# A change to a kernel

A Trainium2 kernel in raw Bass. Each change is traced through the code before it is run; then its result is given, and at the end why.

## The inputs

From the reference program:

~~~python
kernel_name = 'mk_decoder_postln_d1_seqx_r8_d5aff5'
~~~

The reference program's inputs, by name, type and shape:

~~~text
x: float32 [64, 64, 256]
ctx_2048: float32 [64, 64, 256]
mask_1xSxS2_ff0: float32 [1, 64, 64]
L0_attn_qkv: float32 [256, 768]
L0_attn_o_proj: float32 [256, 256]
L0_attn_gamma: float32 [256]
L0_attn_beta: float32 [256]
L0_xattn_Wq: float32 [256, 2048]
L0_xattn_bq: float32 [2048]
L0_xattn_Wk: float32 [256, 512]
L0_xattn_bk: float32 [512]
L0_xattn_Wv: float32 [256, 512]
L0_xattn_bv: float32 [512]
L0_xattn_Wo: float32 [2048, 256]
L0_xattn_qn_w: float32 [128]
L0_xattn_kn_w: float32 [128]
L0_ffn_gate_w: float32 [64, 256]
L0_ffn_gu_w: float32 [64, 128, 256]
L0_ffn_dp_w: float32 [64, 256, 64]
L0_ffn_sh_gate_w: float32 [64, 256]
L0_ffn_sh_up_w: float32 [64, 256]
L0_ffn_sh_down_w: float32 [256, 64]
L0_ffn_sh_gate1_w: float32 [1, 256]
~~~

## The kernel

This version passes the check below. Parts that the changes do not touch are left out, as marked.

~~~python
from collections import namedtuple
from contextlib import ExitStack
import concourse.bass as bass
from concourse import mybir
F32 = mybir.dt.float32
F32R = mybir.dt.float32r
BF16 = mybir.dt.bfloat16
I32 = mybir.dt.int32
U32 = mybir.dt.uint32
ALU = mybir.AluOpType
ACT = mybir.ActivationFunctionType
AX = mybir.AxisListType
P = 128
B, S, D = 64, 64, 256
C = D // P
N = B * S
TILES = N // P
HEADS, KV, HD = 16, 4, 128
PAIRS = HEADS // 2
QW, KW = HEADS * HD, KV * HD
# ... lines 21 to 48 left out
HI, LO = 0, 1
PASSES = ((HI, HI), (LO, HI), (HI, LO))
def decoder(nc, x, ctx, mask, qkv, o_proj, gamma, beta, wq, bq, wk, bk, wv, bv, wo, qn_w, kn_w, router, gate_up,
# ... lines 52 to 62 left out
    count = kept.enter_context(nc.sbuf_tensor("count", [P, EXPERTS], F32))
# ... lines 64 to 74 left out
    attention = {name: nc.alloc_semaphore(name) for name in ATTENTION_SIGNALS}
    attention_phase(nc, attention, x, ctx, mask, qkv, o_proj, gamma, beta, wq, bq, wk, bk, wv, bv, wo, qn_w, kn_w,
                    router, x1_d, slot_d, row_d, meta_d, place_d, first_d, bound_d, count, jump, gate_up, down, gu, dp,
                    places, rows, slot_of, weights, scattered, xrow)
    nc.clear_and_free_semaphores(list(attention.values()))
    nc.all_engine_barrier()
    expert = {name: nc.alloc_semaphore(name) for name in EXPERT_SIGNALS}
    combine = {name: nc.alloc_semaphore(name) for name in COMBINE_SIGNALS}
    expert_phase(nc, expert, combine, out, slot_d, row_d, meta_d, y_d, shared_d, place_d, first_d, bound_d, count, jump, w8, gu, dp,
                 places, rows, slot_of, weights, scattered, down)
    kept.close()
Tile = namedtuple("Tile", "n slot uses")
def wait_alone(eng, signal, count, held):
    eng.wait_ge(signal, count)
# ... lines 89 to 100 stand in the diff
qt_copied scored cross_masked cross_max cross_shifted cross_exp cross_sum cross_recip cross_probs cross_pt
cross_pt_copied cross_out ot_hi ot_lo cross_proj h2_done h2_stats h2_moments h2_var h2_rstd x2_normed x2_transposed
x2t_copied routed logits_copied top8 top_removed top_mask top_bias route_exp shared_exp route_kept route_sum
shared_plus route_recip shared_gate route_w
pool_held rows_cleared slots_cleared pages_cleared rows_numbered order_made tables_made
mid_step beyond_found beyond_moved moved
counted_up found row_found depth tables_out
token_named ranked placed counted slots_kept slots_sorted meta_stored row_stored0 row_stored1
""".split()
def attention_phase(nc, sig, x, ctx, mask, qkv, o_proj, gamma, beta, wq, bq, wk, bk, wv, bv, wo, qn_w, kn_w, router,
                    x1_d, slot_d, row_d, meta_d, place_d, first_d, bound_d, count, jump, gate_up, down, gu, dp,
                    places, rows, slot_of, weights, scattered, xrow):
    with ExitStack() as stack:
        def sb(name, shape, dt=F32):
# ... lines 115 to 123 stand in the diff
        bkv_b = sb("bkv_b", [P, 2 * KW])
        gamma_b = sb("gamma_b", [P, D])
        beta_b = sb("beta_b", [P, D])
        x_in = sb("x_in", [P, D])
# ... lines 128 to 136 stand in the diff
        k2 = sb("k2", [P, KV, HD])
        v2_new = sb("v2_new", [P, KW])
        k2s = sb("k2s", [P, KV, HD])
        with nc.sbuf_tensor("wo_stage", [P, HEADS * D], F32) as wo_stage:
            pass
        o2t = [sb(f"o2t{n}", [P, HEADS, P], F32R) for n in (HI, LO)]
        wo_w = [sb(f"wo_w{n}", [P, HEADS, D], F32R) for n in (HI, LO)]
        router_w = sb("router_w", [P, C, EXPERTS + 1])
        stage_b = sb("stage_b", [P, HEADS * D])
        mask_t = sb("mask_t", [P, S])
        causal = sb("causal", [P, P])
        identity = sb("identity", [P, P])
        minus_half = sb("minus_half", [P, HEADS])
        qn_c = sb("qn_c", [P, 1])
# ... lines 151 to 177 left out
        kv_stage = stage_b[:, 0:C * 2 * KW]
        qkv_stage = stage_b[:, C * 2 * KW:C * (2 * KW + 3 * D)]
# ... lines 180 to 191 left out
        x2t = sb("x2t", [P, C, P])
# ... lines 193 to 197 left out
        before = sb("before", [P, P], BF16)
# ... lines 199 to 216 left out
        sh_p = sb("sh_p", [P, 1])
        def bank(name, n):
            return stack.enter_context(nc.psum_tensor(name, [P, n, 512], F32))
        bank_a, bank_b, bank_c, bank_d, bank_e = bank("bank_a", 2), bank("bank_b", 1), bank("bank_c", 2), \
            bank("bank_d", 2), bank("bank_e", 1)
        bank_r = bank_e[:, 0, 0:D]
        turns = [bank_c[:, 0, :], bank_c[:, 1, :], bank_e[:, 0, :]]
        def split3(w):
            return w.rearrange("(c p) n -> p c n", p=P)
        def at(tile, stage, *which):
            if tile is not None:
                stage(tile.n, *which)
        def at_slot(tile, stage, *which):
            if tile is not None:
# ... lines 231 to 238 stand in the diff
        def pipeline(eng, step, until=TILES, ahead=None, middle=None):
            def peeled(i):
                step(*(Tile(i - k, (i - k) % 2, (i - k) // 2) if 0 <= i - k < TILES else None
                       for k in range(LAG + 1)))
            for i in range(FIRST):
                if ahead:
                    ahead(i)
                peeled(i)
            def looped(low, high):
                with eng.Fori(low // 2, high // 2) as two:
                    for j in range(2):
                        step(*(Tile(2 * two + (j - k), (j - k) % 2, two + (j - k) // 2) for k in range(LAG + 1)))
            if middle:
                looped(FIRST, MIDDLE + LAG)
# ... lines 253 to 260 left out
        def _(sp):
# ... lines 262 to 267 left out
            def load_x_residual(t):
                sp.wait_ge(sig["h1_done"], t)
# ... lines 270 to 273 left out
                sp.dma_start(x1_res[:, :], x1_d[bass.ts(t, P), :]).then_inc(sig["x1_res_loaded"], 16)
            def store_x1(t):
                sp.wait_ge(sig["x1_normed"], t + 1)
                sp.dma_start(x1_d[bass.ts(t, P), :], x1[:, :]).then_inc(sig["x1_stored"], 16)
            def store_row(tile):
                t, slot, uses = tile
                wait_alone(sp, sig["x2_normed"], t + 1, sig["sp_held"])
                wait_alone(sp, sig["token_named"], t + 1, sig["sp_held"])
                wait_alone(sp, sig["shared_gate"], t + 1, sig["sp_held"])
                sp.wait_ge(sig["slots_sorted"], t + 1)
                sp.dma_start(row_d[bass.ts(t, P), :], xrow[slot][:, :])\
                    .then_inc(sig[f"row_stored{slot}"], 16)
            def store_meta(t):
                wait_alone(sp, sig["slots_kept"], t + 1, sig["sp_held"])
# ... lines 288 to 295 stand in the diff
                own = dp[0:INNER, :].rearrange("p (g a h n) -> p g a h n", g=GROUPS, a=GROUP, h=2)
                for g in range(GROUPS):
                    for h in range(2):
                        sp.dma_start(own[:, g, :, h, :],
                                     down[g, h * INNER:(h + 1) * INNER, :].rearrange("p (a n) -> p a n", a=GROUP))\
                          .then_inc(weights["dp_in"], 16)
                sp.dma_start(dp[INNER:P, 8 * D:9 * D], down[GROUPS - 1, 0:INNER, 2 * D:3 * D])\
                  .then_inc(weights["dp_in"], 16)
            gate_up_groups = gu[:, 0:EPAIRS * 512].rearrange("p (g n) -> p g n", g=GROUPS)
            def load_gate_up(low, high):
                for g in range(low, high):
                    sp.dma_start(gate_up_groups[:, g, :], gate_up[g, :, :]).then_inc(weights["gu_in"], 16)
            def load_most_gate_up():
                sp.wait_ge(sig["q_transposed"], 2 * TILES)
# ... lines 310 to 315 left out
            def more(t):
                return t is not None and not (isinstance(t, int) and t + 1 >= TILES)
# ... lines 318 to 320 left out
            def clear(t):
                if isinstance(t, int) and t < FAR_FROM:
                    for first in range(*chunks.get(t, (0, 0)), 8):
                        sp.dma_start(regions[:, first:first + 8, :],
# ... lines 325 to 332 left out
            def step(a, b, c, d, e, f):
# ... lines 334 to 336 left out
                if c is not None and more(c.n):
                    load_ctx(c.n + 1)
                at(d, load_x1_residual)
                at(a, clear)
                at(b, store_x1)
                if c is not None and isinstance(c.n, int) and c.n == TILES - 1:
                    load_down()
                if d is not None and isinstance(d.n, int) and d.n == TILES - 1:
                    load_most_gate_up()
                if e is not None and isinstance(e.n, int) and e.n == TILES - 1:
                    load_last_gate_up()
                at_slot(e, store_row)
                at(e, store_meta)
            sp.dma_start(x_in[:, :], x[0:P, :]).then_inc(sig["x_loaded"], 16)
# ... lines 351 to 356 stand in the diff
            sp.dma_start(ctx_in[:, :, :], ctx[:, :, 0:P]).then_inc(sig["ctx_loaded"], 16)
            def ahead(i):
                if i == 1:
                    sp.dma_start(q_work[:, :].rearrange("p (c n) -> p c n", c=C), split3(wq))\
                      .then_inc(sig["wq_loaded"], 16)
                    sp.dma_start(wo_stage[:, :].rearrange("p (h n) -> p h n", h=HEADS),
                                 wo.rearrange("(h p) n -> p h n", p=P)).then_inc(sig["wo_loaded"], 16)
                    sp.wait_ge(sig["rows_cleared"], 3)
            pipeline(sp, step, TILES - 2, ahead, middle=all_pages_sent)
            def pass_tables():
                sp.wait_ge(sig["depth"], 21)
                sp.dma_start(first_d.rearrange("(p c) a -> p c a", p=P), whole_small[:, 0, :, :]).then_inc(sig["tables_out"], 16)
                sp.dma_start(bound_d.rearrange("k (p c) -> p k c", p=P), bounds[:, :, :])\
# ... lines 370 to 381 left out
        def _(pool):
# ... lines 383 to 387 left out
            nc.gpsimd.memset(p1t[:, :], 1.0).then_inc(sig["order_made"], 1)
# ... lines 389 to 394 left out
            for part in scan:
                nc.gpsimd.memset(part[:, 0:EXPERTS], 0.0).then_inc(sig["tables_made"], 1)
# ... lines 397 to 403 left out
            nc.gpsimd.affine_select(out=p1t[:, :], in_=p1t[:, :], compare_op=ALU.is_ge, fill=0.0,
                                    base=-1, pattern=[[1, P]], channel_multiplier=-1).then_inc(sig["order_made"], 1)
            pool.wait_ge(sig["order_made"], 2)
            nc.gpsimd.tensor_copy(before[:, :], p1t[:, :]).then_inc(sig["tables_made"], 1)
            nc.gpsimd.memset(identity[:, :], 0.0).then_inc(sig["identity_zeroed"], 1)
            nc.gpsimd.memset(causal[:, :], 0.0).then_inc(sig["causal_zeroed"], 1)
            pool.wait_ge(sig["identity_zeroed"], 1)
            nc.gpsimd.affine_select(out=identity[:, :], in_=identity[:, :], compare_op=ALU.not_equal, fill=1.0,
# ... lines 412 to 420 left out
            pool.wait_ge(sig["norm_loaded"], 32)
            def ahead(i):
                if i == 1:
                    pool.wait_ge(sig["wkv_hi"], 1)
                    nc.gpsimd.tensor_tensor(flat(wkv_w[LO][:, :, :]), kv_stage,
                                            flat(wkv_w[HI][:, :, :]).bitcast(F32), ALU.subtract)\
                        .then_inc(sig["wkv_lo"], 1)
# ... lines 428 to 432 left out
            def power_h1(t):
                power("h1_rstd", h1_rs[:, :], h1_ve[:, :], 1, "h1_var", t + 1)
            def power_h2(t):
                power("h2_rstd", h2_rs[:, :], h2_ve[:, :], 1, "h2_var", t + 1)
            def scale_x(t):
                pool.wait_ge(sig["x_hat"], t + 1)
                nc.gpsimd.tensor_tensor(x_g[:, :], x_hat[:, :], gamma_b[:, :], ALU.mult).then_inc(sig["x_scaled"], 1)
                pool.wait_ge(sig["x_scaled"], t + 1)
                nc.gpsimd.tensor_tensor(x_n[:, :], x_g[:, :], beta_b[:, :], ALU.add).then_inc(sig["x_normed"], 1)
# ... lines 442 to 451 left out
            def scale_keys(t):
                pool.wait_ge(sig["k_rstd"], t + 1)
                nc.gpsimd.tensor_tensor(k2s[:, :, :], k2[:, :, :], k2_rs[:, :].unsqueeze(2).to_broadcast([P, KV, HD]),
                                        ALU.mult).then_inc(sig["k_normed"], 1)
            def bias_values(t):
                if isinstance(t, int) and t == 0:
                    pool.wait_ge(sig["small_loaded"], 16 * SMALL)
                pool.wait_ge(sig["v2_copied"], t + 1)
                pool.wait_ge(sig["cross_out"], 2 * t)
                nc.gpsimd.tensor_tensor(flat(v2[:, :, :]), v2_new[:, :], bkv_b[:, KW:2 * KW], ALU.add)\
                    .then_inc(sig["v2_biased"], 1)
            def scatter(tile, k):
                t, slot, uses = tile
                if k == 0:
                    if isinstance(t, int) and t == 0:
# ... lines 467 to 503 left out
                pool.wait_ge(sig["pages_cleared"], 16 * FAR_STEPS)
            pipeline(pool, step, ahead=ahead, middle=far_pages_ready)
        @block.tensor
        def _(pe):
            def transpose_in(target, source):
                for c in range(C):
                    last = nc.tensor.transpose(target[:, c * P:(c + 1) * P], source[:, c * P:(c + 1) * P],
                                               identity[:, :])
                return last
            def product(target, left, right):
                for n, (a, b) in enumerate(PASSES):
                    for c in range(C):
                        last = nc.tensor.matmul(target, left[a][:, c, :], right(b, c), start=(n == 0 and c == 0),
                                                stop=(n == len(PASSES) - 1 and c == C - 1))
# ... lines 518 to 543 stand in the diff
                pe.wait_ge(sig["self_probs"], t + 1)
                pe.wait_ge(sig["x1_lo"], t)
# ... lines 546 to 563 stand in the diff
            def query_project(t, g):
                if isinstance(t, int) and t == 0 and g == 0:
                    pe.wait_ge(sig["wq_lo"], 1)
                if g == 0:
                    pe.wait_ge(sig["x1_lo"], t + 1)
                if g < 2:
                    pe.wait_ge(sig["cross_masked"], 2 * t)
                elif g == 2:
                    pe.wait_ge(sig["kt_copied"], t)
                    if not (isinstance(t, int) and t < 3):
                        pe.wait_ge(sig["counted"], t - 2)
                else:
                    pe.wait_ge(sig["q_biased"], 4 * t + 1)
                product(turns[g % 3], x1t, lambda b, c: wq_w[b][:, c, g * 512:(g + 1) * 512])\
                    .then_inc(sig["q_projected"], 1)
            def key_project(t):
                if isinstance(t, int) and t == 0:
                    pe.wait_ge(sig["wkv_lo"], 1)
                pe.wait_ge(sig["ctx_lo"], t + 1)
                pe.wait_ge(sig["q_biased"], 4 * t + 2)
                product(turns[1], ctxt, lambda b, c: wkv_w[b][:, c, 0:KW]).then_inc(sig["k_projected"], 1)
            def value_project(t):
                pe.wait_ge(sig["q_biased"], 4 * t + 3)
                product(turns[2], ctxt, lambda b, c: wkv_w[b][:, c, KW:2 * KW]).then_inc(sig["v2_projected"], 1)
            def query_transpose(t, n):
# ... lines 589 to 594 left out
                for h in range(half):
                    last = nc.tensor.transpose(bank_c[:, h // 4, (h % 4) * P:(h % 4 + 1) * P], q2s[:, n * half + h, :],
                                               identity[:, :])
                last.then_inc(sig["q_transposed"], 1)
            def key_transpose(t):
                pe.wait_ge(sig["k_normed"], t + 1)
                if isinstance(t, int) and t < 2:
# ... lines 602 to 604 left out
                for g in range(KV):
                    last = nc.tensor.transpose(bank_e[:, 0, g * P:(g + 1) * P], k2s[:, g, :], identity[:, :])
                last.then_inc(sig["k_transposed"], 1)
            def cross_score(t):
                pe.wait_ge(sig["kt_copied"], t + 1)
                pe.wait_ge(sig["qt_copied"], 2 * t + 2)
                for n in range(2):
                    for p in range(PAIRS):
                        last = nc.tensor.matmul(bank_c[:, n, p * S:(p + 1) * S],
                                                q2t[:, n, 2 * p:2 * p + 2, :].rearrange("p h s -> p (h s)"),
                                                k2t[:, p // 2, n * S:(n + 1) * S], start=True, stop=True)
                    last.then_inc(sig["scored"], 1)
            def cross_probs_transpose(t):
                pe.wait_ge(sig["cross_probs"], t + 1)
                pe.wait_ge(sig["h2_done"], t)
                for p in range(PAIRS):
                    last = nc.tensor.transpose(bank_d[:, p // 4, (p % 4) * P:(p % 4 + 1) * P],
                                               s2[:, p, :, :].rearrange("p a b -> p (a b)"), identity[:, :])
                last.then_inc(sig["cross_pt"], 1)
            def cross_attend(t, m):
# ... lines 625 to 629 left out
                for g in range(2 * m, 2 * m + 2):
                    for n in range(2):
                        last = nc.tensor.matmul(bank_d[:, n, (g % 2) * 256:(g % 2 + 1) * 256],
                                                v2[n * S:(n + 1) * S, g, :], p2t[n * S:(n + 1) * S, 2 * g:2 * g + 2, :],
                                                start=True, stop=True)
                last.then_inc(sig["cross_out"], 1)
            def cross_output(t):
                if isinstance(t, int) and t == 0:
                    pe.wait_ge(sig["wo_lo"], 1)
                pe.wait_ge(sig["ot_lo"], 4 * t + 4)
                for n, (a, b) in enumerate(PASSES):
                    for h in range(HEADS):
                        last = nc.tensor.matmul(bank_d[:, 0, 0:D], o2t[a][:, h, :], wo_w[b][:, h, :],
                                                start=(n == 0 and h == 0),
                                                stop=(n == len(PASSES) - 1 and h == HEADS - 1))
                last.then_inc(sig["cross_proj"], 1)
            def x2_transpose(tile):
# ... lines 647 to 649 left out
                pe.wait_ge(sig["v2_copied"], min(t + 3, TILES) if isinstance(t, int) else t + 3)
                transpose_in(bank_r, xrow[slot]).then_inc(sig["x2_transposed"], 1)
            def route_score(t):
                pe.wait_ge(sig["x2t_copied"], t + 1)
                for c in range(C):
                    last = nc.tensor.matmul(bank_r[:, 0:EXPERTS + 1], x2t[:, c, :], router_w[:, c, :],
                                            start=(c == 0), stop=(c == C - 1))
                last.then_inc(sig["routed"], 1)
            def rank(t):
                if isinstance(t, int) and t == 0:
                    pe.wait_ge(sig["tables_made"], TABLES)
                pe.wait_ge(sig["top_mask"], t + 1)
                pe.wait_ge(sig["kt_copied"], min(t + 3, TILES) if isinstance(t, int) else t + 3)
                nc.tensor.matmul(bank_r[:, 0:EXPERTS], before[:, :], chosen[:, :], start=True, stop=True)
                nc.tensor.matmul(bank_r[:, EXPERTS:2 * EXPERTS], ones[:, :], chosen[:, :], start=True, stop=True)\
                    .then_inc(sig["ranked"], 1)
            def step(a, b, c, d, e, f):
                at(c, self_attend)
                at(d, query_transpose, 0)
# ... lines 669 to 675 stand in the diff
                at(b, self_score)
                at(f, rank)
                at(e, cross_attend, 1)
                at(d, cross_score)
                at(c, x1_transpose)
                at(a, x_transpose)
                at(e, cross_output)
                at(c, query_project, 0)
                at(c, query_project, 1)
                at(c, query_project, 2)
                at(c, query_project, 3)
                at(b, self_probs_transpose)
                at(d, cross_probs_transpose)
# ... lines 689 to 695 stand in the diff
            def copy(done, target, source, start, count):
                act.wait_ge(sig[start], count)
                nc.scalar.activation(target, source, ACT.Copy).then_inc(sig[done], 1)
            def self_exp(t):
                act.wait_ge(sig["self_bias"], t + 1)
                nc.scalar.activation(p1[:, :], s1[:, :], ACT.Exp, bias=s1_bias[:, :], scale=SELF_SCALE,
                                     accum_out=p1_sum[:, :]).then_inc(sig["self_exp"], 1)
                if isinstance(t, int) and t == 0:
                    copy("wq_hi", flat(wq_w[HI][:, :, :]), q_work[:, :], "wq_loaded", 16)
            def square_queries(t, g):
                act.wait_ge(sig["q_biased"], 4 * t + g + 1)
                for h in range(4 * g, 4 * g + 4):
                    last = nc.scalar.activation(q2s[:, h, :], q2[:, h, :], ACT.Square, accum_out=q2_ss[:, h:h + 1])
                last.then_inc(sig["q_sumsq"], 1)
            def square_keys(t):
                act.wait_ge(sig["k_biased"], t + 1)
                for g in range(KV):
                    last = nc.scalar.activation(k2s[:, g, :], k2[:, g, :], ACT.Square, accum_out=k2_ss[:, g:g + 1])
# ... lines 714 to 731 stand in the diff
                act.wait_ge(sig["v2_projected"], t)
                copy("ctx_hi", flat(ctxt[HI][:, :, :]), flat(ctx_in[:, :, :]), "ctx_loaded", 16 * t + 16)
            def copy_values(t):
                act.wait_ge(sig["v2_biased"], t)
                copy("v2_copied", v2_new[:, :], turns[2], "v2_projected", t + 1)
                if isinstance(t, int) and t == 0:
                    copy("wo_hi", flat(wo_w[HI][:, :, :]), wo_stage[:, :], "wo_loaded", 16)
            def copy_cross_probs(t):
                copy("cross_pt_copied", flat(p2t[:, :, :]), flat(bank_d[:, :, :]), "cross_pt", t + 1)
            def copy_x2(t):
                act.wait_ge(sig["routed"], t)
                copy("x2t_copied", flat(x2t[:, :, :]), bank_r, "x2_transposed", t + 1)
            def copy_keys(t):
                if isinstance(t, int) and t == 0:
                    act.wait_ge(sig["key_scale"], 1)
                act.wait_ge(sig["k_transposed"], t + 1)
                nc.scalar.activation(flat(k2t[:, :, :]), bank_e[:, 0, :], ACT.Copy, scale=key_scale[:, :])\
                    .then_inc(sig["kt_copied"], 1)
            def copy_queries(t, n):
                copy("qt_copied", q2t[:, :, n * half:(n + 1) * half, :].rearrange("p b h s -> p h b s"),
                     flat(bank_c[:, :, :]).rearrange("p (h b s) -> p h b s", b=2, s=S), "q_transposed", 2 * t + n + 1)
            def cross_exp(t):
                act.wait_ge(sig["cross_shifted"], t + 1)
                rows = s2[:, :, :, :].rearrange("p a b c -> p (a b c)")
                nc.scalar.activation(rows, rows, ACT.Exp).then_inc(sig["cross_exp"], 1)
            def cross_out_high(t, m):
                if isinstance(t, int) and t == 0 and m == 0:
                    act.wait_ge(sig["wo_lo"], 1)
                for n in range(2):
                    copy("ot_hi", o2t[HI][:, m * half:(m + 1) * half, n * S:(n + 1) * S],
                         bank_d[:, n, :].rearrange("p (h s) -> p h s", s=S), "cross_out", 2 * t + m + 1)
            def route_exp(t):
                act.wait_ge(sig["top_bias"], t + 1)
                nc.scalar.activation(rexp[:, :], logits[:, 0:EXPERTS], ACT.Exp, bias=top_neg[:, :])\
                    .then_inc(sig["route_exp"], 1)
# ... lines 767 to 776 stand in the diff
                at(c, x1_high)
                at(b, self_exp)
                at(a, x_high)
                at(d, cross_exp)
                at(c, ctx_high)
                at(c, square_queries, 0)
                at(c, square_queries, 1)
                at(b, copy_self_probs)
                at(d, copy_cross_probs)
                at(c, square_queries, 2)
                at(c, square_queries, 3)
                at(c, copy_values)
                at(c, square_keys)
# ... lines 790 to 805 stand in the diff
            def low(done, target, source, high, ready, count):
                dve.wait_ge(sig[ready], count)
                nc.vector.tensor_tensor(target, source, high.bitcast(F32), ALU.subtract).then_inc(sig[done], 1)
            def moments(source, stat, mv, ve, name, n1):
                nc.vector.bn_stats(stat[:, :], source[:, :]).then_inc(sig[name + "_stats"], 1)
                wait_alone(dve, sig[name + "_stats"], n1, sig["dve_held"])
                nc.vector.bn_aggr(mv[:, :], stat[:, :]).then_inc(sig[name + "_moments"], 1)
                dve.wait_ge(sig[name + "_moments"], n1)
                nc.vector.tensor_scalar_add(ve[:, :], mv[:, 1:2], LN_EPS).then_inc(sig[name + "_var"], 1)
            def normalise(done, target, source, mv, rs, name, n1):
                dve.wait_ge(sig[name + "_rstd"], n1)
                nc.vector.tensor_scalar(target, source[:, :], mv[:, 0:1], rs[:, :], ALU.subtract, ALU.mult)\
                    .then_inc(sig[done], 1)
            def x_moments(t):
                dve.wait_ge(sig["x_loaded"], 16 * t + 16)
                moments(x_in, x_stat, x_mv, x_ve, "x", t + 1)
# ... lines 822 to 828 stand in the diff
                dve.wait_ge(sig["self_scored"], t + 1)
                nc.vector.tensor_tensor(s1[:, :], bank_a[:, 1, 0:P], causal[:, :], ALU.add)\
                    .then_inc(sig["self_masked"], 1)
                dve.wait_ge(sig["self_masked"], t + 1)
                nc.vector.reduce_max(s1_max[:, :], s1[:, :], AX.X).then_inc(sig["self_max"], 1)
                dve.wait_ge(sig["self_max"], t + 1)
                nc.vector.tensor_scalar_mul(s1_bias[:, :], s1_max[:, :], -SELF_SCALE).then_inc(sig["self_bias"], 1)
            def self_normalise(t):
                dve.wait_ge(sig["self_exp"], t + 1)
                nc.vector.reciprocal(p1_rec[:, :], p1_sum[:, :]).then_inc(sig["self_recip"], 1)
                dve.wait_ge(sig["self_recip"], t + 1)
                nc.vector.tensor_scalar_mul(p1n[:, :], p1[:, :], p1_rec[:, :]).then_inc(sig["self_probs"], 1)
                if isinstance(t, int) and t == 0:
                    low("wq_lo", flat(wq_w[LO][:, :, :]), q_work[:, :], flat(wq_w[HI][:, :, :]), "wq_hi", 1)
            def x1_add(t):
                dve.wait_ge(sig["self_proj"], t + 1)
                dve.wait_ge(sig["x_res_loaded"], 16 * t + 16)
                nc.vector.scalar_tensor_tensor(h1[:, :], x_res[:, :], 2.0, bank_b[:, 0, 0:D], ALU.mult, ALU.add)\
                    .then_inc(sig["h1_done"], 1)
                dve.wait_ge(sig["h1_done"], t + 1)
# ... lines 849 to 852 left out
            def x1_low(t):
                low("x1_lo", flat(x1t[LO][:, :, :]), bank_b[:, 0, 0:D], flat(x1t[HI][:, :, :]), "x1_hi", t + 1)
            def ctx_low(t):
                low("ctx_lo", flat(ctxt[LO][:, :, :]), flat(ctx_in[:, :, :]), flat(ctxt[HI][:, :, :]), "ctx_hi", t + 1)
            def bias_keys(t):
                dve.wait_ge(sig["k_projected"], t + 1)
                nc.vector.tensor_tensor(flat(k2[:, :, :]), turns[1], bkv_b[:, 0:KW], ALU.add)\
# ... lines 860 to 864 left out
            def key_square(t):
                mean_square(k2_ss[:, :], k2_ve[:, :], "k", t + 1)
                if isinstance(t, int) and t == 0:
                    low("wo_lo", flat(wo_w[LO][:, :, :]), wo_stage[:, :], flat(wo_w[HI][:, :, :]), "wo_hi", 1)
# ... lines 869 to 880 left out
            def cross_mask(t, n):
                dve.wait_ge(sig["scored"], 2 * t + n + 1)
                nc.vector.tensor_tensor(s2[:, :, n, :], bank_c[:, n, :].rearrange("p (a e) -> p a e", e=S),
# ... lines 884 to 902 left out
            def cross_out_low(t, m):
                for n in range(2):
                    low("ot_lo", o2t[LO][:, m * half:(m + 1) * half, n * S:(n + 1) * S],
                        bank_d[:, n, :].rearrange("p (h s) -> p h s", s=S),
                        o2t[HI][:, m * half:(m + 1) * half, n * S:(n + 1) * S], "ot_hi", 4 * t + 2 * m + n + 1)
            def x2_add(t):
                dve.wait_ge(sig["cross_proj"], t + 1)
                dve.wait_ge(sig["x1_res_loaded"], 16 * t + 16)
                nc.vector.tensor_tensor(h2[:, :], x1_res[:, :], bank_d[:, 0, 0:D], ALU.add).then_inc(sig["h2_done"], 1)
                dve.wait_ge(sig["h2_done"], t + 1)
                moments(h2, h2_stat, h2_mv, h2_ve, "h2", t + 1)
            def x2_norm(tile):
                t, slot, uses = tile
                if isinstance(t, int) and t < 2:
# ... lines 917 to 984 left out
            def place(tile):
                t, slot, uses = tile
                n1 = t + 1
                if isinstance(t, int) and t == 0:
# ... lines 989 to 1015 left out
            expert, pair, group, by_pair, by_group, earlier, n_to, n_before, depth, jump_to, jump_before, jumped, moved, held, \
                far, over, back, skipped, row, start, short, first, base_row, scaled = (small[:, n, :] for n in range(24))
# ... lines 1018 to 1042 left out
            def table_find(c):
# ... lines 1044 to 1053 left out
                for n, (out, bound, values) in enumerate(((earlier, cum, tiles), (n_before, cum, counts), (n_to, opened, counts),
# ... lines 1055 to 1092 left out
            def table_starts():
# ... lines 1094 to 1103 left out
                nc.vector.tensor_scalar(first, row, 0.0, None, ALU.max).then_inc(sig["depth"], 1)
                dve.wait_ge(sig["depth"], 18)
                nc.vector.scalar_tensor_tensor(bounds[:, 2, :], depth, float(P), first, ALU.mult,
                                               ALU.subtract).then_inc(sig["depth"], 1)
                nc.vector.tensor_tensor(rowi[:, :, 0], first, base_row, ALU.add).then_inc(sig["depth"], 1)
                nc.vector.tensor_tensor(bounds[:, 0, :], first, base_row, ALU.add).then_inc(sig["depth"], 1)
# ... lines 1110 to 1143 left out
            def ahead(i):
                if i == 0:
                    dve.wait_ge(sig["causal_made"], 1)
                elif i == 2:
                    dve.wait_ge(sig["small_loaded"], 16 * SMALL)
# ... lines 1149 to 1177 left out
def expert_phase(nc, sig, end, out, slot_d, row_d, meta_d, y_d, shared_d, place_d, first_d, bound_d, count, jump, w8, gu, dp,
                 places, rows, slot_of, weights, scattered, down):
    with ExitStack() as stack:
        def sb(name, shape, dt=F32):
            return stack.enter_context(nc.sbuf_tensor(name, shape, dt))
# ... lines 1183 to 1198 left out
        identity = sb("identity3", [P, P])
        x_in = [sb(f"x_rows{n}", [P, 2, XW]) for n in range(8)]
        xt = [sb(f"x_turned{n}", [P, 2, C, P]) for n in range(2)]
# ... lines 1202 to 1206 left out
        part = sb("part", [P, 1])
# ... lines 1208 to 1228 left out
        META_STEPS, META_TILES = (4, 16, 60, 88), TILES // 4
        steps_of = {step: s for s, step in enumerate(order)}
# ... lines 1231 to 1251 left out
        def _(sp):
# ... lines 1253 to 1296 left out
            for s in range(STEPS):
# ... lines 1298 to 1301 left out
                if s in META_STEPS:
                    t = META_STEPS.index(s) * META_TILES
                    rows_of = slice(t * P, (t + META_TILES) * P)
                    home = t % (2 * META_TILES)
                    if t >= 2 * META_TILES:
                        sp.wait_ge(sig["w_summed"], t - META_TILES)
                    sp.dma_start(metas[:, home:home + META_TILES, :], meta_d[rows_of, :].rearrange("(t p) e -> p t e", p=P))\
# ... lines 1309 to 1331 left out
        def _(pool):
            nc.gpsimd.memset(identity[:, :], 0.0).then_inc(sig["identity_zeroed3"], 1)
            pool.wait_ge(sig["identity_zeroed3"], 1)
            nc.gpsimd.affine_select(out=identity[:, :], in_=identity[:, :], compare_op=ALU.not_equal, fill=1.0,
# ... lines 1336 to 1340 left out
            fill(part[:, :], [[0, 1]], 0, 1)
# ... lines 1342 to 1366 left out
        def _(pe):
# ... lines 1368 to 1377 left out
            def turn_x(s):
# ... lines 1379 to 1381 left out
                for j in range(2):
                    for c in range(C):
                        mm = nc.tensor.transpose(bank_x[:, s % 2, (2 * j + c) * P:(2 * j + c + 1) * P],
                                                 x_in[s % 8][:, j, c * P:(c + 1) * P], identity[:, :])
                mm.then_inc(sig["x_turned"], 1)
            def gate_and_up(s):
# ... lines 1388 to 1396 left out
                for j in range(2):
                    first = held[s][2 * j] if sparse(s) else shared_at[0]
                    for c in range(C):
                        w = gu[:, bass.ds(first + c * P, 512)].rearrange("p (w x) -> p w x", w=2)[:, :, 0:INNER]
                        mm = nc.tensor.matmul(bank_g[:, s % 2, j * P:(j + 1) * P], xt[s % 2][:, j, c, :], w,
                                              start=(c == 0), stop=(c == C - 1))
                mm.then_inc(sig["gate_up_done"], 1)
            def turn_inner(s):
# ... lines 1405 to 1407 left out
                nc.tensor.transpose(bank_i[:, s % 2, 0:P], inter[s % 2][:, :, :].rearrange("p j x -> p (j x)"),
                                    identity[:, :]).then_inc(sig["inner_turned"], 1)
# ... lines 1410 to 1431 left out
            def gather(t):
# ... lines 1433 to 1439 left out
                nc.tensor.matmul(sums, identity[:, :], shared, start=True, stop=False)
                for n in range(BY_PE):
                    pe.wait_ge(end["weighed"], BY_PE * t + n + 1)
                    mm = nc.tensor.matmul(sums, identity[:, :], weighed[t % 3][:, n, :], start=False,
# ... lines 1444 to 1494 left out
        def _(dve):
            def table_slots():
                dve.wait_ge(sig["numbered"], 2)
                dve.wait_ge(weights["tables_in"], 48)
                nc.vector.tensor_scalar(slot_of[:, 0, :], slot_of[:, 0, :], part[:, :], None, ALU.add)\
                    .then_inc(sig["slots_numbered"], 1)
                nc.vector.tensor_scalar(slot_of[:, 1, :], slot_of[:, 1, :], part[:, :], None, ALU.is_le)\
                    .then_inc(sig["slots_open"], 1)
                nc.vector.tensor_scalar(slot_of[:, 2, :], slot_of[:, 2, :], part[:, :], None, ALU.is_gt)\
# ... lines 1504 to 1544 left out
            def copy_y(s):
# ... lines 1546 to 1552 left out
                home = shared_kept[:, 2 * number(s):2 * number(s) + 2, :] if stays(s) else y[s % 4]
                for j in range(2):
                    last = nc.vector.scalar_tensor_tensor(home[:, j, :], bank_y[:, j, 0:D],
                                                          x_in[s % 8][:, j, GATE:GATE + 1], x_in[s % 8][:, j, 0:D],
                                                          ALU.mult, ALU.add)
                last.then_inc(sig["y_copied"], 1)
# ... lines 1559 to 1636 left out
def kernel(**inputs):
# ... lines 1638 to 1646 left out
    gu = gu.reshape(GROUPS, GROUP, 2, 2, INNER, C, P).transpose(0, 6, 1, 3, 5, 2, 4)
# ... lines 1648 to 1654 left out
    arrays = {
        "x": of("x").reshape(N, D), "ctx": of("ctx_2048").reshape(N, C, P).transpose(2, 1, 0),
        "mask": of("mask_1xSxS2_ff0").reshape(S, S),
        "qkv": of("L0_attn_qkv"), "o_proj": of("L0_attn_o_proj"), "gamma": of("L0_attn_gamma"),
# ... lines 1659 to 1671 left out
~~~

## The check

Each version is built for the chip and then run in the instruction-level simulator with its race detector on. The run must end, and the outputs must be finite and agree with the reference within bounds. A version can fail by a data race, a semaphore race, a deadlock, NaN or inf, wrong values, a read of memory that it has not written, or a refusal by the build. The simulator fills memory that was never written with NaN and refuses most reads of bytes that still belong to an earlier tile.

## Change 1, to the kernel above

~~~diff
--- before.py
+++ after.py
@@ -89,12 +89,12 @@
     eng.sem_inc(held)
 ATTENTION_SIGNALS = """
 dve_held sp_held
-norm_loaded qkv_loaded wkv_loaded wq_loaded wo_loaded small_loaded
-qkv_hi qkv_lo wkv_hi wkv_lo wq_hi wq_lo wo_hi wo_lo
+norm_loaded qkv_loaded o_loaded wkv_loaded wq_loaded wo_loaded small_loaded
+w_turned w_copied gh_made gh_hi gh_lo wkv_hi wkv_lo wq_hi wq_lo wo_hi wo_lo
 key_scale_a key_scale constants identity_zeroed identity_made causal_zeroed causal_half causal_made
 x_loaded x_res_loaded x1_res_loaded x1_stored x_stats x_moments x_var x_rstd x_hat x_scaled x_normed xn_transposed
-xn_hi xn_lo qk_projected v_projected qk_copied v_copied qk_transposed qkt_copied self_scored self_masked self_max
-self_bias self_exp self_recip self_probs self_pt self_pt_copied self_out self_ot self_proj h1_done h1_stats h1_moments h1_var
+xn_hi xn_lo xn_kept uw_projected uw_copied u_transposed ut_copied self_scored self_masked self_max
+self_bias self_exp self_recip self_probs self_pt self_pt_copied self_proj h1_done h1_stats h1_moments h1_var
 h1_rstd x1_normed x1_transposed x1_hi x1_lo
 ctx_loaded ctx_hi ctx_lo k_projected v2_projected k_biased v2_copied v2_biased k_sumsq k_var k_rstd
 k_normed k_transposed kt_copied q_projected q_biased q_sumsq q_var q_rstd q_normed_a q_normed_b q_transposed
@@ -115,9 +115,13 @@
             return stack.enter_context(nc.sbuf_tensor(name, shape, dt))
         wq_w = [sb(f"wq_w{n}", [P, C, QW], F32R) for n in (HI, LO)]
         wkv_w = [sb(f"wkv_w{n}", [P, C, 2 * KW], F32R) for n in (HI, LO)]
-        qkv_w = [sb(f"qkv_w{n}", [P, C, 3 * D], F32R) for n in (HI, LO)]
-        x_g, x_n, v = (sb(name, [P, D]) for name in ("x_g", "x_n", "v"))
-        qk = sb("qk", [P, 2 * D])
+        gh_w = [sb(f"gh_w{n}", [P, C, 2 * D], F32R) for n in (HI, LO)]
+        xn_t = sb("xn_t", [P, C, P])
+        ut = sb("ut", [P, C, P])
+        sb("projection_home_rest", [P, 2 * D])
+        x_g, x_n = (sb(name, [P, D]) for name in ("x_g", "x_n"))
+        sb("value_home", [P, D])
+        uw = sb("uw", [P, 2 * D])
         o_w = sb("o_w", [P, C, D])
         q_work = sb("q_work", [P, 2 * QW])
         bq_b = sb("bq_b", [P, QW])
@@ -128,9 +132,9 @@
         x_res = sb("x_res", [P, D])
         x_hat = sb("x_hat", [P, D])
         xnt = [sb(f"xnt{n}", [P, C, P], F32R) for n in (HI, LO)]
-        qkt = sb("qkt", [P, 2 * C, P])
+        sb("turned_home", [P, 2 * C, P])
         s1, p1, p1n, p1t = (sb(name, [P, P]) for name in ("s1", "p1", "p1n", "p1t"))
-        o1t = sb("o1t", [P, C, P])
+        sb("turned_output_home", [P, C, P])
         x1t = [sb(f"x1t{n}", [P, C, P], F32R) for n in (HI, LO)]
         ctx_in = sb("ctx_in", [P, C, P])
         ctxt = [sb(f"ctxt{n}", [P, C, P], F32R) for n in (HI, LO)]
@@ -231,8 +235,9 @@
                 stage(tile, *which)
         def flat(a):
             return a.rearrange("p a b -> p (a b)")
+        turned_weights = flat(k2[:, :, :]), flat(k2s[:, :, :]), v2_new[:, :]
         half = HEADS // 2
-        SMALL = 9
+        SMALL = 8
         LAG = 5
         FIRST = LAG + 1
         TABLES = 8
@@ -288,8 +293,8 @@
                 sp.wait_ge(sig["route_w"], t + 1)
                 sp.dma_start(meta_d[bass.ts(t, P), :], meta[:, :]).then_inc(sig["meta_stored"], 16)
             def load_down():
-                sp.wait_ge(sig["qk_projected"], TILES)
-                sp.wait_ge(sig["v_projected"], TILES)
+                sp.wait_ge(sig["uw_projected"], TILES)
+                sp.wait_ge(sig["self_proj"], TILES)
                 sp.wait_ge(sig["q_projected"], 4 * TILES)
                 sp.wait_ge(sig["k_projected"], TILES)
                 sp.wait_ge(sig["v2_projected"], TILES)
@@ -351,6 +356,7 @@
             for part, source in ((gamma_b, gamma), (beta_b, beta)):
                 sp.dma_start(part[:, :], source.partition_broadcast(P)).then_inc(sig["norm_loaded"], 16)
             sp.dma_start(qkv_stage.rearrange("p (c n) -> p c n", c=C), split3(qkv)).then_inc(sig["qkv_loaded"], 16)
+            sp.dma_start(o_w[:, :, :], split3(o_proj)).then_inc(sig["o_loaded"], 16)
             kv_parts = kv_stage.rearrange("p (c n) -> p c n", c=C)
             sp.dma_start(kv_parts[:, :, 0:KW], split3(wk)).then_inc(sig["wkv_loaded"], 16)
             sp.dma_start(kv_parts[:, :, KW:2 * KW], split3(wv)).then_inc(sig["wkv_loaded"], 16)
@@ -518,26 +524,21 @@
                 return last
             def x_transpose(t):
                 pe.wait_ge(sig["x_normed"], t + 1)
-                pe.wait_ge(sig["qkt_copied"], t)
+                pe.wait_ge(sig["ut_copied"], t)
                 transpose_in(bank_a[:, 0, :], x_n).then_inc(sig["xn_transposed"], 1)
             def self_project(t):
                 if isinstance(t, int) and t == 0:
-                    pe.wait_ge(sig["qkv_lo"], 1)
+                    pe.wait_ge(sig["gh_lo"], 1)
                 pe.wait_ge(sig["xn_lo"], t + 1)
-                product(bank_a[:, 1, :], xnt, lambda b, c: qkv_w[b][:, c, 0:2 * D]).then_inc(sig["qk_projected"], 1)
-                product(bank_a[:, 0, 0:D], xnt, lambda b, c: qkv_w[b][:, c, 2 * D:3 * D])\
-                    .then_inc(sig["v_projected"], 1)
+                product(bank_a[:, 1, :], xnt, lambda b, c: gh_w[b][:, c, :]).then_inc(sig["uw_projected"], 1)
             def self_transpose(t):
-                pe.wait_ge(sig["qk_copied"], t + 1)
-                pe.wait_ge(sig["v_copied"], t + 1)
-                for c in range(2 * C):
-                    last = nc.tensor.transpose(bank_a[:, 0, c * P:(c + 1) * P], qk[:, c * P:(c + 1) * P],
-                                               identity[:, :])
-                last.then_inc(sig["qk_transposed"], 1)
+                pe.wait_ge(sig["uw_copied"], t + 1)
+                pe.wait_ge(sig["xn_kept"], t + 1)
+                transpose_in(bank_a[:, 0, :], uw).then_inc(sig["u_transposed"], 1)
             def self_score(t):
-                pe.wait_ge(sig["qkt_copied"], t + 1)
+                pe.wait_ge(sig["ut_copied"], t + 1)
                 for c in range(C):
-                    last = nc.tensor.matmul(bank_a[:, 1, 0:P], qkt[:, c, :], qkt[:, C + c, :], start=(c == 0),
+                    last = nc.tensor.matmul(bank_a[:, 1, 0:P], ut[:, c, :], xn_t[:, c, :], start=(c == 0),
                                             stop=(c == C - 1))
                 last.then_inc(sig["self_scored"], 1)
             def self_probs_transpose(t):
@@ -546,18 +547,8 @@
                 nc.tensor.transpose(bank_b[:, 0, 0:P], p1n[:, :], identity[:, :]).then_inc(sig["self_pt"], 1)
             def self_attend(t):
                 pe.wait_ge(sig["self_pt_copied"], t + 1)
-                for c in range(C):
-                    last = nc.tensor.matmul(bank_b[:, 0, c * P:(c + 1) * P], v[:, c * P:(c + 1) * P], p1t[:, :],
-                                            start=True, stop=True)
-                last.then_inc(sig["self_out"], 1)
-            def self_output(t):
-                if isinstance(t, int) and t == 0:
-                    pe.wait_ge(sig["small_loaded"], 16 * SMALL)
-                pe.wait_ge(sig["self_ot"], t + 1)
-                for c in range(C):
-                    last = nc.tensor.matmul(bank_b[:, 0, 0:D], o1t[:, c, :], o_w[:, c, :], start=(c == 0),
-                                            stop=(c == C - 1))
-                last.then_inc(sig["self_proj"], 1)
+                nc.tensor.matmul(bank_b[:, 0, 0:D], p1t[:, :], uw[:, D:2 * D], start=True, stop=True)\
+                    .then_inc(sig["self_proj"], 1)
             def x1_transpose(t):
                 pe.wait_ge(sig["x1_normed"], t + 1)
                 transpose_in(bank_b[:, 0, :], x1).then_inc(sig["x1_transposed"], 1)
@@ -669,7 +660,6 @@
                 at_slot(f, x2_transpose)
                 at(b, self_project)
                 at(f, route_score)
-                at(c, self_output)
                 at(b, self_transpose)
                 at(d, key_transpose)
                 at(d, query_transpose, 1)
@@ -689,7 +679,27 @@
                 at(c, key_project)
                 at(c, value_project)
                 at(d, cross_attend, 0)
+            def weight_products():
+                parts = qkv_stage.rearrange("p (c n) -> p c n", c=C)
+                homes = bank_d[:, 0, :], bank_d[:, 1, :], bank_b[:, 0, :]
+                pe.wait_ge(sig["qkv_loaded"], 16)
+                for n, home in enumerate(homes):
+                    for j in range(C):
+                        for c in range(C):
+                            last = nc.tensor.transpose(home[:, j * D + c * P:j * D + (c + 1) * P],
+                                                       parts[:, c, n * D + j * P:n * D + (j + 1) * P], identity[:, :])
+                    last.then_inc(sig["w_turned"], 1)
+                turned = [part.rearrange("p (j d) -> p j d", j=C) for part in turned_weights]
+                pe.wait_ge(sig["w_copied"], 3)
+                pe.wait_ge(sig["o_loaded"], 16)
+                for c in range(C):
+                    for first, left, right in ((0, turned[0], turned[1]), (D, turned[2], o_w)):
+                        for j in range(C):
+                            last = nc.tensor.matmul(bank_c[:, c, first:first + D], left[:, j, c * P:(c + 1) * P],
+                                                    right[:, j, :], start=(j == 0), stop=(j == C - 1))
+                last.then_inc(sig["gh_made"], 1)
             pe.wait_ge(sig["identity_made"], 1)
+            weight_products()
             pipeline(pe, step)
         @block.scalar
         def _(act):
@@ -714,18 +724,15 @@
                 last.then_inc(sig["k_sumsq"], 1)
             def x_high(t):
                 copy("xn_hi", flat(xnt[HI][:, :, :]), bank_a[:, 0, 0:D], "xn_transposed", t + 1)
+                copy("xn_kept", flat(xn_t[:, :, :]), bank_a[:, 0, 0:D], "xn_transposed", t + 1)
                 if isinstance(t, int) and t == 0:
                     copy("wkv_hi", flat(wkv_w[HI][:, :, :]), kv_stage, "wkv_loaded", 32)
-            def copy_qk(t):
-                copy("qk_copied", qk[:, :], bank_a[:, 1, :], "qk_projected", t + 1)
-            def copy_v(t):
-                copy("v_copied", v[:, :], bank_a[:, 0, 0:D], "v_projected", t + 1)
-            def copy_qkt(t):
-                copy("qkt_copied", flat(qkt[:, :, :]), bank_a[:, 0, :], "qk_transposed", t + 1)
+            def copy_uw(t):
+                copy("uw_copied", uw[:, :], bank_a[:, 1, :], "uw_projected", t + 1)
+            def copy_ut(t):
+                copy("ut_copied", flat(ut[:, :, :]), bank_a[:, 0, 0:D], "u_transposed", t + 1)
             def copy_self_probs(t):
                 copy("self_pt_copied", p1t[:, :], bank_b[:, 0, 0:P], "self_pt", t + 1)
-            def copy_self_out(t):
-                copy("self_ot", flat(o1t[:, :, :]), bank_b[:, 0, 0:D], "self_out", t + 1)
             def x1_high(t):
                 copy("x1_hi", flat(x1t[HI][:, :, :]), bank_b[:, 0, 0:D], "x1_transposed", t + 1)
             def ctx_high(t):
@@ -767,10 +774,9 @@
                 nc.scalar.activation(sh_e[:, :], logits[:, EXPERTS:EXPERTS + 1], ACT.Exp, scale=-1.0)\
                     .then_inc(sig["shared_exp"], 1)
             def step(a, b, c, d, e, f):
-                at(b, copy_qk)
-                at(b, copy_v)
+                at(b, copy_uw)
                 at(f, route_exp)
-                at(b, copy_qkt)
+                at(b, copy_ut)
                 at(d, copy_keys)
                 at(d, copy_queries, 1)
                 at(e, cross_out_high, 1)
@@ -790,16 +796,16 @@
                 at(d, cross_out_high, 0)
                 at(e, copy_x2)
                 at(c, copy_queries, 0)
-                at(b, copy_self_out)
-            copy("qkv_hi", flat(qkv_w[HI][:, :, :]), qkv_stage, "qkv_loaded", 16)
             for part, source in ((bq_b[:, :], bq), (bkv_b[:, 0:KW], bk), (bkv_b[:, KW:2 * KW], bv)):
                 act.dma_start(part, source.partition_broadcast(P)).then_inc(sig["small_loaded"], 16)
             for n in range(2):
                 act.dma_start(mask_t[n * S:(n + 1) * S, :], mask).then_inc(sig["small_loaded"], 16)
             act.dma_start(qn_c[:, :], qn_w.rearrange("(p a) -> p a", a=1)).then_inc(sig["small_loaded"], 16)
             act.dma_start(kn_c[:, :], kn_w.rearrange("(p a) -> p a", a=1)).then_inc(sig["small_loaded"], 16)
-            act.dma_start(o_w[:, :, :], split3(o_proj)).then_inc(sig["small_loaded"], 16)
             act.dma_start(router_w[:, :, :], split3(router)).then_inc(sig["small_loaded"], 16)
+            for n, (home, source) in enumerate(zip(turned_weights, (bank_d[:, 0, :], bank_d[:, 1, :], bank_b[:, 0, :]))):
+                copy("w_copied", home, source, "w_turned", n + 1)
+            copy("gh_hi", flat(gh_w[HI][:, :, :]), flat(bank_c[:, :, :]), "gh_made", 1)
             pipeline(act, step)
         @block.vector
         def _(dve):
@@ -822,7 +828,7 @@
             def x_norm(t):
                 normalise("x_hat", x_hat[:, :], x_in, x_mv, x_rs, "x", t + 1)
                 if isinstance(t, int) and t == 0:
-                    low("qkv_lo", flat(qkv_w[LO][:, :, :]), qkv_stage, flat(qkv_w[HI][:, :, :]), "qkv_hi", 1)
+                    low("gh_lo", flat(gh_w[LO][:, :, :]), flat(bank_c[:, :, :]), flat(gh_w[HI][:, :, :]), "gh_hi", 1)
             def x_low(t):
                 low("xn_lo", flat(xnt[LO][:, :, :]), bank_a[:, 0, 0:D], flat(xnt[HI][:, :, :]), "xn_hi", t + 1)
             def self_mask(t):
~~~

### Trace

1. The hunks, in order.
   - SBUF: `qkv_w` becomes `gh_w`, `xn_t`, `ut` and a filler; `v`, `qkt`, `o1t` become fillers; `qk` becomes `uw`.
   - `turned_weights` views `k2`, `k2s`, `v2_new`; `SMALL` goes from 9 to 8.
   - `load_down` waits on `uw_projected` and `self_proj`; the `o_w` load moves to SP.
   - PE: `self_project`, `self_transpose`, `self_score` and `self_attend` are rewritten, `self_output` is removed, and `weight_products` on banks b, c, d is added.
   - ACT: `xn_kept`, `copy_uw`, `copy_ut`, `w_copied` and `gh_hi`.
   - DVE: `gh_lo` from `bank_c`.

2. Space and layout. Old `qkv_w`: 2 × 2 × 768 × 4 = 12288 bytes. New: `gh_w` 2 × 2 × 512 × 4 = 8192, `xn_t` 1024, `ut` 1024, filler 2048, total 12288. `value_home`, `turned_home` and `turned_output_home` match `v`, `qkt` and `o1t`. Later offsets do not move.

3. The small loads. ACT issues three biases, two masks, `qn_c`, `kn_c` and `router_w`: 8, equal to `SMALL`. With `self_output` goes PE's own wait for them. Can `route_score(0)` read `router_w` early? DVE waits `16 * SMALL` in `ahead(2)`, and tile 0 reaches routing through DVE's `x2_add` and the steps after it, which follow that wait. Ordered.

4. Is `weight_products` correct? Each home is 512 fp32, one bank. `home[j*D + c*P]` receives the transpose of `parts[:, c, n*D + j*P ...]`, so `turned[n][p, j, d]` is W_n[d, jP+p]. The first product sums over j and p to Wq·Wkᵀ. The second is Wv·o_proj, since `split3` puts row jP+p in `o_w[:, j]`. Then (x·Wq·Wkᵀ)·xᵀ is the score, and P·(x·Wv·o_proj) is the old projected output. The two groups in each `bank_c` bank run one after the other on disjoint columns; the second start clears bits, not data, as the Trainium skill's PSUM page states. Values agree up to rounding.

5. Are the start-up buffers ordered? `w_turned` 1, 2, 3 release ACT copies of `bank_d` 0, `bank_d` 1 and `bank_b`; PE meanwhile writes only a different bank. PE waits `w_copied` 3 and `o_loaded` 16. `gh_hi` waits `gh_made`, and `gh_lo` waits `gh_hi`. The first `self_project` waits `gh_lo`, so the later users of `bank_c` follow both readers. DVE overwrites `k2` after `k_projected`, ACT overwrites `k2s` after `k_biased` and `v2_new` after `v2_projected`, all later than PE's reads.

6. Can start-up deadlock? PE needs only `identity_made` and the SP loads before its transposes. ACT's copies need only PE; DVE at tile 0 needs `gh_hi`. No edge returns from these to `x_normed`. No cycle in the printed lines.

7. Is single-buffered `uw` overwritten before `self_attend` reads it? In one trip, tiles t (c) and t+1 (b): PE issues `self_attend(t)` first and `self_project(t+1)` later. `copy_uw(t+1)` waits `uw_projected` t+2. Matmuls complete in program order, so the read is finished. At tile 31, `uw_projected` 32 comes after `self_attend(30)`.

8. `xn_t`: `self_score(t)` precedes `x_transpose(t+1)` on PE, and ACT's next `xn_kept` waits for that transpose. `ut` is rewritten after `u_transposed` of t+1, which also follows `self_score(t)`. At the end, `load_down` waits `self_proj` at 32, after the last score, so the weight region's new contents are finished there.

9. Bank a, slot 1: `self_project(t+1)` overwrites what `self_mask(t)` read. `self_attend(t)` precedes it and depends on `self_pt_copied(t)`, thus on the mask. `self_score` waits `ut_copied`, after `uw_copied`. Closed.

10. Bank a, slot 0, PE writes. `self_transpose` waits `xn_kept`, and earlier PE work waited `xn_lo`, so both readers are done. `x_transpose(t)` waits `ut_copied` t. Closed against PE.

11. The two readers of slot 0 against each other. ACT issues `copy("xn_hi", ..., bank_a[:, 0, 0:D], "xn_transposed", t + 1)`, then `copy("xn_kept", ..., bank_a[:, 0, 0:D], "xn_transposed", t + 1)`. DVE's `x_low` runs `low("xn_lo", ..., bank_a[:, 0, 0:D], ..., "xn_hi", t + 1)`. Does anything put `xn_kept` before `x_low`? For t = 0, `xn_hi` = 1 releases DVE exactly as ACT begins its second read. DVE does not wait `xn_kept`, and ACT's second copy does not wait `xn_lo`. Tiles 1 and 31 have the same pair.

12. Both accesses cover all 128 partitions and the same 256 columns of one bank. The PSUM page counts a ScalarE read beside a VectorE read on one bank and quadrant as a collision, reported as an error with wrong data for the readers. Before the change ACT's next read of slot 0 was `copy_v`, after `v_projected`, which PE reached only past `xn_lo`. The added copy removes that separation.

13. Are the other bank pairs alike? `gh_hi`/`gh_lo` and `x1_hi`/`x1_lo` each have one ACT read finished before the DVE read. `cross_out_low` counts `ot_hi` per bank. Only `xn_kept` stands unordered.

14. Weighing. Arithmetic, space, start-up and buffer reuse close. The unordered pair of step 11 recurs on every tile; bytes are only read, so it counts if the bank conflict is checked for two reads, as the hardware rule says. The forecast is a PSUM bank conflict between ACT's `xn_kept` and DVE's `x_low`, with the doubt resting on the read-read nature of the pair.

Verdict before the run: it fails with a data race (chance of passing: 42 in 100).

### Result

The version failed with a data race.

~~~text
PsumBankConflict: PSUM bank conflict (core 0): DVE READ(bank_a) and the earlier Activation READ(bank_a) both use PSUM bank 0, partitions 0-31, and nothing orders them: the earlier instruction is Activation instruction #14 and engine DVE is only synchronized with Activation instructions through #13.
Prior Instruction I-3056 : ACT Activation wait:S[xn_transposed]>=1 out=[dt.float32@xn_t_set:[[256, 128], [1, 256]]] in=[dt.float32@bank_a_set:[[1024, 128], [1, 256]], 0, 1, 0] func=ActivationFunctionType.Copy  update:S[xn_kept]++1
Current Instruction I-3697 : DVE TensorTensor wait:S[xn_hi]>=1 out=[dt.float32r@xnt1_set:[[256, 128], [1, 256]]] in=[dt.float32@bank_a_set:[[1024, 128], [1, 256]], dt.float32@xnt0_set:[[256, 128], [1, 256]]] op=AluOpType.subtract  update:S[xn_lo]++1
~~~

## Why change 1 failed

Another version passed the same check. Against the failing version:

~~~diff
--- before.py
+++ after.py
@@ -723,8 +723,8 @@
                     last = nc.scalar.activation(k2s[:, g, :], k2[:, g, :], ACT.Square, accum_out=k2_ss[:, g:g + 1])
                 last.then_inc(sig["k_sumsq"], 1)
             def x_high(t):
+                copy("xn_kept", flat(xn_t[:, :, :]), bank_a[:, 0, 0:D], "xn_transposed", t + 1)
                 copy("xn_hi", flat(xnt[HI][:, :, :]), bank_a[:, 0, 0:D], "xn_transposed", t + 1)
-                copy("xn_kept", flat(xn_t[:, :, :]), bank_a[:, 0, 0:D], "xn_transposed", t + 1)
                 if isinstance(t, int) and t == 0:
                     copy("wkv_hi", flat(wkv_w[HI][:, :, :]), kv_stage, "wkv_loaded", 32)
             def copy_uw(t):
~~~

`x_high` issues two ACT copies that read `bank_a[:, 0, 0:D]`: first `xn_hi`, then `xn_kept`. DVE's `x_low` reads the same columns and waits only for `xn_hi` at `t + 1`. At tile 0 the first copy raises `xn_hi` to 1. That releases I-3697 while I-3056, the next ACT copy, may still be reading. The message says as much: the earlier instruction is Activation #14 and DVE is synchronized only through #13.

The deciding rule is in the PSUM skill page and the message: two engines on one bank and quadrant must be ordered, reads against reads included.

The repair issues `xn_kept` first and `xn_hi` last, so the increment DVE waits for comes from the later ACT read. The skill pages call ACT's queue strict FIFO, and the checker accepts completion of the later copy as covering the earlier one. PE's waits on `xn_lo` and `xn_kept` are unchanged. This is a cure, since the order now holds on every tile, not a silenced check.

A chip could be harmed too: the page measures ScalarE-read with VectorE-read on one bank and quadrant as `PSUM_COLLISION`, with wrong data for the readers, when they overlap. The failing version was not run on a chip.

The trace in hindsight. Steps 11 and 12 decided it: the second ACT read of slot 0 has no order with `x_low`, and read against read counts as a collision. The result settles the doubt in step 14 about "the read-read nature of the pair": the checker reports exactly that pair, on bank 0 at tile 0. Recounted: `SMALL` is 8 issued loads, and the replaced SBUF region is 12288 bytes both before and after. Step 3 rested partly on left-out lines for the path from DVE's `ahead` wait to routing; the passing version keeps that code. The trace named no second fault.

To carry over. When a second copy out of a PSUM bank is added beside one whose semaphore releases another engine's read of that bank, check that the released engine waits for the last of the copies, reads included.
